# A change to a kernel

A Trainium2 kernel in Tile. Each change is traced through the code before it is run; then its result is given, and at the end why.

## The inputs

The reference program's inputs, by name, type and shape:

~~~text
x: float32 [384, 1024]
src: int32 [6528]
dst: int32 [6528]
edge_type_5: int32 [6528]
L0_gnn_edge_type_weights: float32 [4]
L0_gnn_wq: float32 [1024, 1024]
L0_gnn_bq: float32 [1024]
L0_gnn_wk: float32 [1024, 1024]
L0_gnn_bk: float32 [1024]
L0_gnn_wv: float32 [1024, 1024]
L0_gnn_bv: float32 [1024]
L0_gnn_wiq: float32 [1024, 1024]
L0_gnn_biq: float32 [1024]
L0_gnn_wik: float32 [1024, 1024]
L0_gnn_bik: float32 [1024]
L0_gnn_wiv: float32 [1024, 1024]
L0_gnn_biv: float32 [1024]
L0_gnn_wo: float32 [1024, 1024]
L0_gnn_bo: float32 [1024]
~~~

## The kernel

This version passes the check below.

~~~python
from contextlib import ExitStack
import concourse.bass as bass
import concourse.tile as tile
from concourse import mybir
from concourse.masks import make_identity
from concourse._compat import with_exitstack
F32 = mybir.dt.float32
F32R = mybir.dt.float32r
I32 = mybir.dt.int32
F16 = mybir.dt.float16
PSC = 32768.0
BF16 = mybir.dt.bfloat16
AF = mybir.ActivationFunctionType
OP = mybir.AluOpType
AX = mybir.AxisListType
N, D, NT, KT, NP = 384, 1024, 3, 8, 8
E = 6528
EC = E // 128
CELLS = N * N
EPS = 1e-5
@with_exitstack
def gnn_kernel(ctx: ExitStack, tc: tile.TileContext, x, edges, erows, etw, wq, wk, wv, wiq, wik, wiv, wo,
               bcol, bo, out):
    nc = tc.nc
    const = ctx.enter_context(tc.tile_pool(name="const", bufs=1))
    big = ctx.enter_context(tc.tile_pool(name="big", bufs=1))
    wpool = ctx.enter_context(tc.tile_pool(name="wpool", bufs=4))
    work = ctx.enter_context(tc.tile_pool(name="work", bufs=2))
    psum = ctx.enter_context(tc.tile_pool(name="psum", bufs=2, space=bass.MemoryType.PSUM))
    dram = ctx.enter_context(tc.tile_pool(name="dram", bufs=1, space=bass.MemoryType.DRAM))
    ctx.enter_context(tc.manual_schedule())
    EB = 6
    NTAB, RNG = 3, EC // 3
    JI = [0, 1, 3, 5, 8, 11, 14, RNG]
    DETECTS = (0, 3, 6, 2, 2, 2, 4, 4, 4, 2, 2, 2, 2, 2, 2, 2)
    ACT, DVE, POOL, SP = nc.scalar, nc.vector, nc.gpsimd, nc.sync
    def bank(tag):
        return psum.tile([128, 512], F32, tag=tag, name=tag, bufs={"g": 3, "a": 1, "s": 4}[tag])
    def home(tag, dtype=F32, n=KT * N):
        return big.tile([128, n], dtype, tag=tag, name=tag)
    chunks = [(n, m) for n in ("v", "q", "k") for m in range(8)]
    chunks += [("iv", j) for j in range(8)]
    for p in range(8):
        chunks += [("iq", p), ("ik", p)]
    chunks += [("o", k) for k in range(8)]
    NCH = len(chunks)
    W = {"v": wv, "q": wq, "k": wk, "iq": wiq, "ik": wik, "iv": wiv, "o": wo}
    units = [[0], [1], [2], [3], [4, 5], [6, 7]] + [[c, c + 1] for c in range(8, 32, 2)]
    unit_of = {c: i for i, u in enumerate(units) for c in u}
    WO = NCH - 8
    raw, whl = {}, {}
    def load(w):
        if w < NCH:
            n, m = chunks[w]
            raw[w] = wpool.tile([128, D], F32, tag="raw", name="raw", bufs=8)
            SP.dma_start(raw[w], W[n][m])
    cols = const.tile([128, 200], F32, name="cols")
    ncol = [0]
    def col(n=1):
        c = ncol[0]
        ncol[0] += n
        return cols[:, c:c + n]
    l1 = const.tile([128, 56], F32, name="l1")
    l1h = l1.bitcast(BF16).rearrange("p (c two) -> p c two", two=2)[:, :, 1]
    t_u, u_u, e_u, pw = col(18), col(18), col(18), col(4)
    u_g = {n: col() for n in ("iq", "ik", "o")}
    t_g = {n: col() for n in ("iq", "ik", "o")}
    def wscale(w):
        n = chunks[w][0]
        if n in u_g:
            return u_g[n]
        return u_u[:, unit_of[w]:unit_of[w] + 1]
    def planes_of(w):
        t = wpool.tile([128, 2, D], F16, tag="whl", name="whl", bufs=8)
        whl[w] = t[:, 0, :], t[:, 1, :]
    def hi(w, eng=None, c=slice(0, D)):
        if w < NCH:
            if w not in whl:
                planes_of(w)
            if eng is None:
                ACT.activation(whl[w][0][:, c], raw[w][:, c], AF.Copy, scale=wscale(w))
            else:
                eng.tensor_scalar(whl[w][0][:, c], raw[w][:, c], wscale(w), None, op0=OP.mult)
    def lo(w, eng=None, c=slice(0, D)):
        if w < NCH:
            (eng or DVE).scalar_tensor_tensor(whl[w][1][:, c], raw[w][:, c], wscale(w), whl[w][0][:, c],
                                              op0=OP.mult, op1=OP.subtract)
    def own_sum(c):
        planes_of(c)
        ACT.activation(whl[c][1].bitcast(BF16), raw[c], AF.Abs, accum_out=l1[:, c:c + 1])
    def pow2(dst, src, floor):
        DVE.tensor_scalar(dst.bitcast(I32), src.bitcast(I32), 0x7F800000, None, op0=OP.bitwise_and)
        DVE.tensor_scalar(dst, dst, floor, 2.0 ** -14, op0=OP.max, op1=OP.mult)
    def bound_mm(i):
        ps = bank("s")
        for j, c in enumerate(units[i]):
            nc.tensor.matmul(ps[:, 0:1], ones.to_broadcast([128, 128]), l1h[:, c:c + 1],
                             start=(j == 0), stop=(j == len(units[i]) - 1))
        return ps
    def bound_scale(i, ps):
        t, u, e = (a[:, i:i + 1] for a in (t_u, u_u, e_u))
        pow2(t, ps[:, 0:1], 1.0e-30)
        DVE.reciprocal(u, t)
        DVE.tensor_scalar(e, t, 2.0 ** -10, None, op0=OP.mult)
    scans = [(n, m) for n in ("iq", "ik", "o") for m in range(8)]
    sbuf = {}
    def scan_load(i):
        if 0 <= i < 24:
            n, m = scans[i]
            sbuf[i] = wpool.tile([128, D], F32, tag="scan", name="scan", bufs=3)
            SP.dma_start(sbuf[i], W[n][m])
    def scan_sum(i):
        if 0 <= i < 24:
            t = sbuf.pop(i)
            ACT.activation(t, t, AF.Abs, accum_out=l1[:, 32 + i:33 + i])
    xall = home("F", n=NT * D)
    xt = [xall[:, t * D:(t + 1) * D] for t in range(NT)]
    xna = home("D", n=NT * D)
    xn = [xna[:, t * D:(t + 1) * D] for t in range(NT)]
    ert = work.tile([128, N], F32, tag="e", name="er", bufs=EB)
    er = ert[:, :2 * EC].bitcast(I32)
    bc = const.tile([128, 48], F32, name="bc")
    ew = const.tile([128, 4], F32, name="ew")
    ed = const.tile([128, 3 * EC], I32, name="ed")
    SP.dma_start(xt[0], x[0:128, :])
    load(0)
    SP.dma_start(xt[1], x[128:256, :])
    SP.dma_start(xt[2], x[256:384, :])
    SP.dma_start(er, erows)
    load(1)
    SP.dma_start(ed, edges)
    SP.dma_start(bc, bcol)
    SP.dma_start(ew, etw.partition_broadcast(128))
    for c in range(2, 7):
        load(c)
    ident = const.tile([128, 128], F32, name="ident")
    make_identity(nc, ident)
    upper = const.tile([128, 128], F32, name="upper")
    epsc, sq, dump, onec = (col() for _ in range(4))
    w8 = col(12)
    ones = onec.bitcast(BF16)[:, 0:1]
    EPSC = 2.0 ** -22
    DVE.memset(epsc, EPS * EPSC)
    ACT.activation(sq, epsc, AF.Sqrt)
    edge = const.tile([128, 4, EC], F32, name="edge")
    key, cnt, val = (edge[:, c, :] for c in range(3))
    idx = edge[:, 3, :].bitcast(I32)
    tmpe = ed.bitcast(F32).rearrange("p (a c) -> p a c", a=3)
    tabs = [dram.tile([CELLS + 128, 1], F32, name=f"tab{g}") for g in range(NTAB)]
    ma = const.tile([128, NT, N], F32, name="ma")
    krow = dram.tile([EC, 128], F32, name="krow")
    zero = work.tile([128, N], F32, tag="e", name="zero", bufs=EB)
    mbt = {}
    def mask_consts():
        POOL.memset(ones, 1.0)
        POOL.memset(upper, 1.0)
        POOL.affine_select(upper, upper, pattern=[[1, 128]], compare_op=OP.is_gt, fill=0.0, base=0,
                           channel_multiplier=-1)
        POOL.iota(dump.bitcast(I32), pattern=[[0, 1]], base=CELLS, channel_multiplier=1)
        POOL.tensor_copy(w8[:, 8:9], dump.bitcast(I32))
        POOL.memset(zero, 0.0)
    def mask_fill():
        POOL.memset(ma, -3.0e38)
        for j in range(NT):
            POOL.tensor_scalar(ma[:, j, j * 128:(j + 1) * 128], ident, 3.0e38, -3.0e38, op0=OP.mult, op1=OP.add)
    def table_clear(g):
        SP.dma_start(tabs[g][:CELLS, :].rearrange("(j p m) o -> p j (m o)", p=128, m=N),
                     zero[:, None, :].to_broadcast([128, NT, N]))
    def mask_keys():
        POOL.tensor_copy(ed.bitcast(F32), ed)
        POOL.tensor_scalar(tmpe[:, 0, :], tmpe[:, 0, :], float(N), None, op0=OP.mult)
        POOL.tensor_tensor(key, tmpe[:, 0, :], tmpe[:, 1, :], OP.add)
    def softplus_a():
        DVE.tensor_scalar(w8[:, 0:4], ew, 0.0, None, op0=OP.max)
        DVE.scalar_tensor_tensor(w8[:, 4:8], ew, -1.0, ew, op0=OP.mult, op1=OP.min)
    def softplus_b():
        ACT.activation(w8[:, 4:8], w8[:, 4:8], AF.Exp)
        ACT.activation(w8[:, 4:8], w8[:, 4:8], AF.Ln, bias=1.0)
        ACT.activation(sq, epsc, AF.Exp)
    def softplus_c():
        DVE.tensor_tensor(w8[:, 4:8], w8[:, 4:8], w8[:, 0:4], OP.add)
        DVE.tensor_scalar(w8[:, 4:8], w8[:, 4:8], 8.0, 1.0e-37, op0=OP.mult, op1=OP.max)
    def mask_values():
        t, ty = tmpe[:, 0, :], tmpe[:, 2, :]
        POOL.tensor_scalar(val, ty, 0.0, w8[:, 7:8], op0=OP.is_equal, op1=OP.mult)
        for i in range(4):
            POOL.tensor_scalar(t, ty, float(i + 1), w8[:, 4 + i:5 + i], op0=OP.is_equal, op1=OP.mult)
            POOL.tensor_tensor(val, val, t, OP.add)
    krt = work.tile([128, N], F32, tag="e", name="kr", bufs=EB)
    kf = ert[:, :2 * EC]
    def key_rows():
        POOL.tensor_copy(kf, er)
        POOL.tensor_scalar(kf[:, :EC], kf[:, :EC], float(N), None, op0=OP.mult)
        POOL.tensor_tensor(krt[:, :EC], kf[:, :EC], kf[:, EC:], OP.add)
        SP.dma_start(krow.rearrange("c j -> (c j)").rearrange("(p e) -> p e", p=128), krt[:, :EC])
    rows = {}
    PA = 6
    sc_order = [r * RNG + j for j in range(RNG) for r in range(NTAB)]
    def parts(g):
        return [(r * RNG + g * PA, min(r * RNG + (g + 1) * PA, (r + 1) * RNG)) for r in range(NTAB)]
    krv = {}
    def key_load(g, s):
        if s == 0:
            krv[g] = work.tile([128, 2 * NT * N], F32, tag="pt", name="rows")
        c0, c1 = parts(g)[s]
        dst = krv[g][:, s * PA * 128:(s * PA + c1 - c0) * 128]
        for c in range(c0, c1):
            rows[c] = krv[g][:, (s * PA + c - c0) * 128:(s * PA + c - c0 + 1) * 128]
        SP.dma_start(dst, krow[c0:c1, :].rearrange("c j -> (c j)").partition_broadcast(128))
    def mask_base():
        for j in range(NT):
            d = work.tile([128, N], F32, tag="e", name="d", bufs=EB)
            POOL.tensor_tensor(d[:, :128], ident, w8[:, 7:8].to_broadcast([128, 128]), OP.mult)
            blk = ma[:, j, j * 128:(j + 1) * 128]
            POOL.tensor_tensor(blk, blk, d[:, :128], OP.add)
    def mask_detect(c):
        jk = work.tile([128, 128], BF16, tag="junk", name="junk", bufs=2)
        DVE.scalar_tensor_tensor(jk, rows[c], key[:, c:c + 1], upper,
                                 op0=OP.is_equal, op1=OP.mult, accum_out=cnt[:, c:c + 1])
    def mask_index(j0, j1):
        k, n, i, t0 = (a.rearrange("p (r j) -> p r j", r=NTAB)[:, :, j0:j1] for a in (key, cnt, idx, tmpe[:, 0, :]))
        DVE.scalar_tensor_tensor(t0, n, 2.0 * CELLS, k, op0=OP.mult, op1=OP.add)
        DVE.tensor_scalar(i, t0, w8[:, 8:9], None, op0=OP.min)
    nde, nsc = [0], [0]
    def detects(n):
        for i in range(nde[0], min(EC, nde[0] + n)):
            mask_detect(sc_order[i])
            if i + 1 == NTAB * JI[1]:
                mask_index(JI.pop(0), JI[0])
            nde[0] = i + 1
    def scatters(n):
        for i in range(nsc[0], min(EC, nsc[0] + n)):
            c = sc_order[i]
            POOL.indirect_dma_start(out=tabs[c // RNG],
                                    out_offset=bass.IndirectOffsetOnAxis(ap=idx[:, c:c + 1], axis=0),
                                    in_=val[:, c:c + 1], in_offset=None)
            nsc[0] = i + 1
    def mask_load(g):
        assert nsc[0] == EC
        if g % 2 == 0:
            mbt["t"] = work.tile([128, 2, NT, N], F32, tag="pt", name="mbs")
        mbt[g] = mbt["t"][:, g % 2, :, :]
        POOL.dma_start(mbt[g], tabs[g][:CELLS, :].rearrange("(j p m) o -> p j (m o)", p=128, m=N))
    def mask_select(g):
        DVE.copy_predicated(ma, mbt[g].bitcast(I32), mbt[g])
    hT = home("A", F16, 2 * KT * N).rearrange("p (a k n) -> p a k n", a=2, k=KT)
    lnt = work.tile([128, N], F32, tag="e", name="lnt", bufs=EB)
    lps = {}
    def lcol(t, i, n=1):
        return lnt[:, 24 * t + i:24 * t + i + n]
    def ln_stats(t):
        st = lnt[:, 80 + 12 * t:92 + 12 * t]
        for h in range(2):
            DVE.bn_stats(st[:, 6 * h:6 * h + 6], xt[t][:, h * 512:(h + 1) * 512])
        DVE.bn_aggr(lcol(t, 0, 2), st.rearrange("p (a b) -> p a b", a=2))
    def ln_root(t):
        ACT.activation(lcol(t, 2), lcol(t, 1), AF.Sqrt, bias=epsc, scale=EPSC)
        ACT.activation(lcol(t, 3), lcol(t, 1), AF.Identity, bias=epsc, scale=EPSC)
    def ln_rstd(t):
        root, vq, inv, rstd = (lcol(t, i) for i in (2, 3, 4, 5))
        DVE.reciprocal(inv, root)
        DVE.scalar_tensor_tensor(root, vq, inv, root, op0=OP.mult, op1=OP.add)
        DVE.reciprocal(rstd, root)
        DVE.tensor_scalar(lcol(t, 6), lcol(t, 0), rstd, -1.0, op0=OP.mult, op1=OP.mult)
    def ln_norm(t, c0, c1, eng):
        src, dst = xt[t][:, c0:c1], xn[t][:, c0:c1]
        if eng is ACT:
            ACT.activation(dst, src, AF.Identity, bias=lcol(t, 6), scale=lcol(t, 5))
        else:
            eng.tensor_scalar(dst, src, lcol(t, 0), lcol(t, 5), op0=OP.subtract, op1=OP.mult)
    def ln_turn(t, half):
        ps = lps[t, half] = bank("s" if t < 2 else "ga"[half])
        for j in range(4):
            k = half * 4 + j
            nc.tensor.transpose(ps[:, j * 128:(j + 1) * 128], xn[t][:, k * 128:(k + 1) * 128], ident)
    def hblk(t, half, s):
        return hT[:, s, half * 4:half * 4 + 4, t * 128:(t + 1) * 128]
    def ln_hi(t, half, eng=ACT):
        ps = lps[t, half].rearrange("p (k n) -> p k n", k=4)
        if eng is ACT:
            ACT.activation(hblk(t, half, 0), ps, AF.Relu)
        else:
            eng.tensor_scalar(hblk(t, half, 0), ps, 0.0, None, op0=OP.max)
    def ln_lo(t, half):
        DVE.scalar_tensor_tensor(hblk(t, half, 1), lps[t, half].rearrange("p (k n) -> p k n", k=4), 0.0,
                                 hblk(t, half, 0), op0=OP.max, op1=OP.subtract)
    def warm(n):
        for i in range(n):
            ps = bank("g")
            nc.tensor.transpose(ps[:, :128], ident, ident)
    mask_consts()
    warm(20)
    ln_stats(0)
    ln_root(0)
    ln_rstd(0)
    ln_norm(0, 0, 512, DVE)
    ln_norm(0, 512, D, POOL)
    own_sum(0)
    ln_turn(0, 0)
    ln_turn(0, 1)
    ln_stats(1)
    ln_root(1)
    b0 = bound_mm(0)
    ln_rstd(1)
    ln_norm(1, 0, 512, ACT)
    ln_norm(1, 512, D, POOL)
    ln_hi(0, 0)
    bound_scale(0, b0)
    ln_hi(0, 1)
    ln_stats(2)
    ln_root(2)
    ln_turn(1, 0)
    ln_turn(1, 1)
    hi(0, DVE, slice(0, 512))
    hi(0, DVE, slice(512, D))
    ln_rstd(2)
    ln_norm(2, 0, 512, DVE)
    ln_norm(2, 512, D, ACT)
    ln_hi(1, 0)
    ln_hi(1, 1)
    own_sum(1)
    key_rows()
    for s in range(NTAB):
        key_load(0, s)
    ln_turn(2, 0)
    ln_turn(2, 1)
    lo(0, c=slice(0, 512))
    lo(0, c=slice(512, D))
    ln_hi(2, 0, DVE)
    ln_hi(2, 1)
    ln_lo(0, 0)
    ln_lo(1, 0)
    ln_lo(0, 1)
    ln_lo(1, 1)
    ln_lo(2, 0)
    ln_lo(2, 1)
    b1 = bound_mm(1)
    bound_scale(1, b1)
    hi(1)
    lo(1)
    softplus_a()
    softplus_b()
    mask_keys()
    def mm3(ps, lhi, llo, rhi, rlo, first, last):
        nc.tensor.matmul(ps, lhi, rhi, start=first, stop=False)
        nc.tensor.matmul(ps, lhi, rlo, start=False, stop=False)
        nc.tensor.matmul(ps, llo, rhi, start=False, stop=last)
    def colmm(ps, w, src, k):
        h, l = whl[w]
        mm3(ps[:, :N], h[:, k * 128:(k + 1) * 128], l[:, k * 128:(k + 1) * 128],
            src[:, 0, k, :], src[:, 1, k, :], k == 0, k == KT - 1)
    vkF = home("B").rearrange("p (k n) -> p k n", k=KT)
    vT = home("C", F16, 2 * KT * N).rearrange("p (a k n) -> p a k n", a=2, k=KT)
    qT = home("E", F16, 2 * KT * N).rearrange("p (a k n) -> p a k n", a=2, k=KT)
    fl = {"v": vkF, "k": vkF}
    pl = {"v": vT, "q": qT}
    BI = {"q": 0, "k": 1, "v": 2, "iq": 3, "ik": 4, "iv": 5}
    amax = {n: col(8) for n in "vqk"}
    top = {n: col() for n in "vqk"}
    t_x, u_x, B_x, a_x = ({n: col() for n in "vqk"} for _ in range(4))
    bsum = col(3)
    smx8 = col(8)
    ba = {"q": col(8), "k": col(8)}
    t_A, u_A, t_out, nscale, cc, smx = (col() for _ in range(6))
    sA, bA = col(8), col(8)
    def bias(n):
        return bc[:, BI[n] * 8:BI[n] * 8 + 8]
    def evict(n, m, w, ps):
        ACT.activation(fl[n][:, m, :], ps[:, :N], AF.Identity, bias=bias(n)[:, m:m + 1],
                       scale=e_u[:, unit_of[w]:unit_of[w] + 1])
    def absmax(n, m):
        (DVE if (n, m) in AMX else POOL).tensor_reduce(amax[n][:, m:m + 1], fl[n][:, m, :], axis=AX.X, op=OP.max, apply_absolute_value=True)
    AMX = {(n, m) for n in "vqk" for m in range(8)}
    def x_top(n):
        DVE.tensor_reduce(top[n], amax[n], axis=AX.X, op=OP.max)
    def x_turn(n):
        ps = bank("s")
        nc.tensor.transpose(ps[:, :128], top[n].to_broadcast([128, 128]), ident)
        return ps
    def x_scale(n, ps):
        DVE.tensor_reduce(top[n], ps[:, :128], axis=AX.X, op=OP.max)
        pow2(t_x[n], top[n], 1.0e-3)
        DVE.reciprocal(u_x[n], t_x[n])
    def x_hi(n, k):
        DVE.tensor_scalar(pl[n][:, 0, k, :], fl[n][:, k, :], u_x[n], None, op0=OP.mult)
    def x_lo(n, k):
        DVE.scalar_tensor_tensor(pl[n][:, 1, k, :], fl[n][:, k, :], u_x[n], pl[n][:, 0, k, :],
                                 op0=OP.mult, op1=OP.subtract)
    def bias_sums():
        for i, n in enumerate(("iq", "ik", "iv")):
            ACT.activation(smx8, bias(n), AF.Abs, accum_out=bsum[:, i:i + 1])
    def bias_mm():
        ps = bank("s")
        nc.tensor.matmul(ps[:, 0:3], ones.to_broadcast([128, 128]),
                         bsum.bitcast(BF16).rearrange("p (c two) -> p c two", two=2)[:, :, 1], start=True, stop=True)
        DVE.tensor_copy(bsum, ps[:, 0:3])
    def g_mm(n):
        i = 32 + 8 * ("iq", "ik", "o").index(n)
        ps = bank("s")
        nc.tensor.matmul(ps[:, 0:8], ones.to_broadcast([128, 128]), l1h[:, i:i + 8], start=True, stop=True)
        return ps
    def g_scale(n, ps):
        DVE.tensor_reduce(smx, ps[:, 0:8], axis=AX.X, op=OP.max)
        if n != "o":
            i = "qk".index(n[1])
            DVE.tensor_scalar(B_x[n[1]], u_x[n[1]], 2.0 ** -15, None, op0=OP.mult)
            DVE.scalar_tensor_tensor(smx, bsum[:, i:i + 1], B_x[n[1]], smx, op0=OP.mult, op1=OP.add)
        pow2(t_g[n], smx, 1.0e-30 if n == "o" else 1.0e-3)
        DVE.reciprocal(u_g[n], t_g[n])
        if n != "o":
            DVE.scalar_tensor_tensor(a_x[n[1]], u_x[n[1]], 2.0 ** -15, u_g[n], op0=OP.mult, op1=OP.mult)
            DVE.tensor_scalar(ba[n[1]], bias(n), a_x[n[1]], None, op0=OP.mult)
    def common_scale():
        DVE.tensor_tensor(cc, a_x["q"], a_x["k"], OP.mult)
        DVE.reciprocal(nscale, cc)
        DVE.tensor_scalar(nscale, nscale, -0.125, None, op0=OP.mult)
    def mask_scale(j):
        DVE.tensor_scalar(ma[:, j, :], ma[:, j, :], cc, -3.0e38, op0=OP.mult, op1=OP.max)
    U0 = unit_of[24]
    bob = {}
    def ao_scale():
        DVE.tensor_reduce(smx, t_u[:, U0:U0 + 4], axis=AX.X, op=OP.max)
        DVE.tensor_scalar(smx, smx, t_x["v"], 2.0 ** 30, op0=OP.mult, op1=OP.mult)
        DVE.tensor_tensor(smx, smx, bsum[:, 2:3], OP.add)
        pow2(t_A, smx, 1.0e-30)
        DVE.reciprocal(u_A, t_A)
        DVE.tensor_scalar(pw[:, 0:1], u_A, t_x["v"], None, op0=OP.mult)
        for i in range(2):
            DVE.tensor_scalar(sA[:, i:8:2], t_u[:, U0:U0 + 4], pw[:, 0:1], None, op0=OP.mult)
        DVE.tensor_scalar(bA, bias("iv"), u_A, None, op0=OP.mult)
    def out_scale():
        DVE.tensor_tensor(t_out, t_A, t_g["o"], OP.mult)
    own_at = {0: [2], 1: [3, 4], 2: [5, 6], 3: [7, 8], 4: [9]}
    hi_at = {1: [2], 2: [3], 3: [4, 5], 4: [6], 5: [7]}
    bnd_at = {(0, 6): 2, (1, 3): 3, (2, 3): 4, (3, 3): 5, (5, 1): 6}
    for c in range(10, 32):
        own_at[c - 5] = [c]
    for c in range(8, 34):
        hi_at[c - 2] = [c]
    for i in range(7, len(units)):
        bnd_at[units[i][0] - 3, 1] = i
    SCAN0 = 8
    pend, post = [], []
    def flush(q):
        while q:
            q.pop(0)()
    def slot_head(w):
        flush(pend)
        for c in hi_at.get(w, []):
            hi(c)
        for c in own_at.get(w, []):
            own_sum(c)
        scan_sum(w - SCAN0)
        for c in hi_at.get(w, []):
            lo(c)
        flush(post)
        load(w + 7)
        scan_load(w - SCAN0 + 3)
    def slot_mid(w, k):
        if (w, k) in bnd_at:
            bound_scale(bnd_at[w, k], bound_mm(bnd_at[w, k]))
    X_AT = {9: "v", 17: "q", 25: "k"}
    PL_AT = {}
    for i in range(8):
        PL_AT.setdefault(10 + i, []).append(("v", i))
    for n, s in (("q", 18), ("k", 26)):
        for i in range(8):
            PL_AT.setdefault(s + (i if i < 4 else 4 + (i - 4) // 2), []).append((n, i))
    def slot_extra(w):
        if w in X_AT:
            x_top(X_AT[w])
        for n, k in PL_AT.get(w, []):
            x_hi(n, k)
            x_lo(n, k)
        if w == 0:
            softplus_c()
            mask_values()
        if w < NTAB:
            table_clear(w)
        if 3 <= w < 6:
            key_load(1, w - 3)
        if 9 <= w < 12:
            key_load(2, w - 9)
        if w == 13:
            mask_fill()
        if w == 16:
            mask_base()
        if w == 6:
            bias_sums()
        if w < 24:
            detects(DETECTS[w] if w < 16 else 2)
        if w >= 3:
            scatters(2)
        if w >= 29:
            mask_load(w - 29)
        if w == 29:
            bob["b"] = wpool.tile([128, D], F32, tag="scan", name="scan", bufs=3)
            SP.dma_start(bob["b"], bo.partition_broadcast(128))
        if w >= 31:
            for t in range(NT):
                POOL.tensor_tensor(xt[t], xt[t], bob["b"], OP.add)
    def slot_pe(w, k):
        slot_mid(w, k)
        if w == 7 and k == 3:
            bias_mm()
        if k == 5 and w in X_AT:
            ps = x_turn(X_AT[w])
            post.append(lambda: x_scale(X_AT[w], ps))
        if k == 5 and w == 18:
            ps = g_mm("iq")
            post.append(lambda: g_scale("iq", ps))
        if k == 5 and w == 26:
            ps = g_mm("ik")
            post.append(lambda: g_scale("ik", ps))
            post.append(common_scale)
        if k == 5 and w == 28:
            post.append(ao_scale)
    w = 0
    for n in ("v", "q", "k"):
        if n == "q":
            fl["q"] = home("D").rearrange("p (k n) -> p k n", k=KT)
        for m in range(8):
            slot_head(w)
            slot_extra(w)
            ps = bank("g")
            if w == 0:
                al = (0, N)
                for a, b, ks, (n0, n1) in ((0, 0, range(KT), (0, 256)), (0, 0, range(KT), (256, N)),
                                           (1, 0, range(4), al), (0, 1, range(4), al), (1, 0, range(4, KT), al),
                                           (0, 1, range(4, KT), al)):
                    for k in ks:
                        nc.tensor.matmul(ps[:, n0:n1], whl[0][a][:, k * 128:(k + 1) * 128], hT[:, b, k, n0:n1],
                                         start=(a == b == k == n0 == 0), stop=(b == 1 and k == KT - 1))
                slot_pe(w, 6)
            else:
                for k in range(KT):
                    colmm(ps, w, hT, k)
                    slot_pe(w, k)
            pend.append(lambda n=n, m=m, w=w, ps=ps: (evict(n, m, w, ps), absmax(n, m)))
            w += 1
    pl["k"] = home("A", F16, 2 * KT * N).rearrange("p (a k n) -> p a k n", a=2, k=KT)
    vhl = home("D", F16, NT * 2 * NP * 2 * 64).rearrange("p (t h s d) -> p t h s d", t=NT, h=2 * NP, s=2)
    def v2_evict(u, t, ps):
        a = ps[:, :256].rearrange("p (a b) -> p a b", a=4)
        h, l = (vhl[:, t, 4 * u:4 * u + 4, s, :] for s in range(2))
        ACT.activation(h, a, AF.Copy, scale=2.0 ** -15)
        DVE.scalar_tensor_tensor(l, a, 2.0 ** -15, h, op0=OP.mult, op1=OP.subtract)
    for u in range(4):
        for t in range(NT):
            ps = bank("g")
            for k in range(KT):
                if (t, k) in ((0, 0), (1, 4)):
                    slot_head(w + t)
                    slot_extra(w + t)
                h, l = (a[:, k % 4 * 256:k % 4 * 256 + 256] for a in whl[w + k // 4])
                mm3(ps[:, :256], vT[:, 0, k, t * 128:(t + 1) * 128], vT[:, 1, k, t * 128:(t + 1) * 128], h, l,
                    k == 0, k == KT - 1)
                if t != 1:
                    slot_pe(w + t // 2, k)
            pend.append(lambda u=u, t=t, ps=ps: v2_evict(u, t, ps))
            if t == 1:
                flush(pend)
        w += 2
    kT = pl["k"]
    aoT = home("B", F16, 2 * KT * N).rearrange("p (a k n) -> p a k n", a=2, k=KT)
    qk2 = {}
    gps = {}
    tasks, early = [], pend
    now = [-1]
    W0 = w
    def qk_evict(w):
        n, p = chunks[w]
        g = n[1]
        f = work.tile([128, N], F32, tag="f", name="f", bufs=2)
        ACT.activation(f, gps.pop(w)[:, :N], AF.Identity, bias=ba[g][:, p:p + 1], scale=2.0 ** -15)
        t = qk2[g, p] = work.tile([128, 2, N], F16, tag=g + "2", name=g + "2", bufs=3)
        DVE.tensor_copy(t[:, 0, :], f)
        DVE.tensor_tensor(t[:, 1, :], f, t[:, 0, :], OP.subtract)
    LOPOOL = ()
    def qk_head(w):
        hi(w + 2)
        lo(w + 2, POOL if w + 2 in LOPOOL else None)
        load(w + 7)
    def fill_qk():
        nonlocal w
        for p in range(8):
            for n in ("iq", "ik"):
                tasks.append(lambda w=w: qk_head(w))
                if now[0] < 0:
                    flush(early)
                    flush(tasks)
                gps[w] = bank("g")
                for k in range(KT):
                    colmm(gps[w], w, qT if n == "iq" else kT, k)
                    if now[0] < 0:
                        more(w, k)
                    yield 3
                early.append(lambda w=w: qk_evict(w))
                w += 1
    def more(w, k):
        if k == 1 and w - W0 < 3:
            mask_select(w - W0)
        if k == 4 and w - W0 == 2:
            for j in range(NT):
                mask_scale(j)
        if k == 5 and w == W0 + 2:
            ps = g_mm("o")
            early.append(lambda: g_scale("o", ps))
            early.append(out_scale)
    OT = [(0, 0), (0, 1), (1, 0), (1, 1), (2, 0), (2, 1)]
    oacc = {}
    def omm(a, k, c=(0, 512)):
        t, h = OT[a]
        hh, ll = (z[:, h * 512 + c[0]:h * 512 + c[1]] for z in whl[WO + k])
        mm3(oacc[a][:, c[0]:c[1]], aoT[:, 0, k, t * 128:(t + 1) * 128], aoT[:, 1, k, t * 128:(t + 1) * 128],
            hh, ll, k == 0, k == KT - 1)
    def o_step(k):
        return 3 * k + 9
    def wo_head(k):
        hi(WO + k)
        lo(WO + k)
        load(WO + k + 5)
    def fill_o():
        for k in range(2, 8):
            tasks.append(lambda k=k: wo_head(k))
        for k in range(7):
            for a in range(3):
                while now[0] < o_step(k):
                    yield 0
                if k == 0:
                    oacc[a] = bank("g")
                omm(a, k)
                yield 4
    J = 24
    ma_t = [ma[:, t, :] for t in range(NT)]
    sps, es, sts, pls, avs, aof = {}, {}, {}, {}, {}, {}
    ptv = []
    def pt_setup():
        for _ in range(2):
            f = work.tile([128, 2 * NT * N], F32, tag="pt", name="pt").bitcast(F16)
            ptv.extend(f[:, j * 6 * N:(j + 1) * 6 * N].rearrange("p (c n) -> p c n", c=6) for j in range(2))
    def do_S(j):
        p, t = divmod(j, 3)
        q, k = qk2["q", p], qk2["k", p]
        sps[j] = [bank("s"), bank("s")]
        for i, (a, b) in enumerate(((0, 0), (0, 1), (1, 0))):
            for o in range(2):
                r = slice(o * 64, o * 64 + 64)
                nc.tensor.matmul(sps[j][o][:, :N], q[r, a, t * 128:(t + 1) * 128], k[r, b, :],
                                 start=(i == 0), stop=(i == 2))
    def do_ttr(j, o):
        if o == 0:
            sts[j] = work.tile([128, 8], F32, tag="st", name="st", bufs=5)
            es[j] = [work.tile([128, N], F32, tag="e", name="e", bufs=EB) for _ in range(2)]
        DVE.tensor_tensor_reduce(es[j][o], sps[j][o][:, :N], ma_t[j % 3], nscale, 3.0e38, OP.add, OP.min,
                                 sts[j][:, o:o + 1])
    def do_exp(j, o):
        s = sts[j]
        ACT.activation(es[j][o], es[j][o], AF.Exp, bias=s[:, o:o + 1], scale=-1.0, accum_out=s[:, 2 + o:3 + o])
    def do_norm(j):
        DVE.reciprocal(sts[j][:, 4:6], sts[j][:, 2:4])
        DVE.tensor_scalar(sts[j][:, 4:6], sts[j][:, 4:6], PSC, None, op0=OP.mult)
    def do_hi(j, o):
        if o == 0:
            pls[j] = [work.tile([128, 2, N], F16, tag="pp", name="pp", bufs=6) for _ in range(2)]
        ACT.activation(pls[j][o][:, 0, :], es[j][o], AF.Copy, scale=sts[j][:, 4 + o:5 + o])
    def do_lo(j, o):
        DVE.scalar_tensor_tensor(pls[j][o][:, 1, :], es[j][o], sts[j][:, 4 + o:5 + o], pls[j][o][:, 0, :],
                                 op0=OP.mult, op1=OP.subtract)
    def do_turn(j, o):
        p, t = divmod(j, 3)
        SP.dma_start_transpose(ptv[(2 * p + o) % 4][:, :, t * 128:(t + 1) * 128],
                               pls[j][o].rearrange("p a n -> p (a n)"))
    TERMS = ((0, 0), (1, 0), (0, 1))
    def do_av(p):
        ps = avs[p] = bank("a")
        for k in range(3):
            for j, (sv, sp) in enumerate(TERMS):
                for o in range(2):
                    h = 2 * p + o
                    nc.tensor.matmul(ps[o * 64:o * 64 + 64, :N], vhl[:, k, h, sv, :], ptv[h % 4][:, 3 * sp + k, :],
                                     start=(k == 0 and j == 0), stop=(k == 2 and j == 2))
    def do_ao(p):
        f = aof[p] = work.tile([128, N], F32, tag="aof", name="aof")
        ACT.activation(f, avs.pop(p)[:, :N], AF.Identity, scale=sA[:, p:p + 1], bias=bA[:, p:p + 1])
        ACT.activation(aoT[:, 0, p, :], f, AF.Copy)
        (DVE if p == 7 else POOL).tensor_tensor(aoT[:, 1, p, :], f, aoT[:, 0, p, :], OP.subtract)
    gens = [fill_qk(), fill_o()]
    credit = [0.0]
    def fill(n):
        credit[0] += n
        while credit[0] > 0 and gens:
            try:
                c = next(gens[0])
            except StopIteration:
                gens.pop(0)
                continue
            if c == 0:
                credit[0] = 0.0
                return
            credit[0] -= c
    PRE, RATE = 84, 16
    fill(PRE)
    pt_setup()
    AVLAG = 5
    for j in range(J + 4):
        now[0] = j
        if j < J:
            do_S(j)
        fill(RATE / 2)
        if 0 <= j - AVLAG and (j - AVLAG) % 3 == 0 and (j - AVLAG) // 3 < 8:
            do_av((j - AVLAG) // 3)
        fill(RATE / 2)
        flush(early)
        if 0 <= j - 1 < J:
            for o in range(2):
                do_hi(j - 1, o)
        if j < J:
            do_ttr(j, 0)
            do_ttr(j, 1)
        if 0 <= j - 1 < J:
            for o in range(2):
                do_lo(j - 1, o)
        if j < J:
            do_exp(j, 0)
            do_exp(j, 1)
            do_norm(j)
        if 0 <= j - AVLAG and (j - AVLAG) % 3 == 0 and (j - AVLAG) // 3 < 8:
            do_ao((j - AVLAG) // 3)
        if 0 <= j - 1 < J:
            for o in range(2):
                do_turn(j - 1, o)
        flush(tasks)
    while gens:
        now[0] = 999
        fill(999)
    def finish(a, c=(0, 512)):
        t, h = OT[a]
        y = xall[:, t * D + h * 512 + c[0]:t * D + h * 512 + c[1]]
        DVE.scalar_tensor_tensor(y, oacc[a][:, c[0]:c[1]], t_out, y, op0=OP.mult, op1=OP.add)
        SP.dma_start(out[t * 128:(t + 1) * 128, h * 512 + c[0]:h * 512 + c[1]], y)
    for a in range(3, 6):
        oacc[a] = bank("s")
        for k in range(7):
            omm(a, k)
    for a in range(6):
        omm(a, 7)
        finish(a)
def kernel(x, src, dst, edge_type_5, L0_gnn_edge_type_weights, L0_gnn_wq, L0_gnn_bq, L0_gnn_wk, L0_gnn_bk,
           L0_gnn_wv, L0_gnn_bv, L0_gnn_wiq, L0_gnn_biq, L0_gnn_wik, L0_gnn_bik, L0_gnn_wiv, L0_gnn_biv,
           L0_gnn_wo, L0_gnn_bo):
    import numpy as np
    import concourse.bacc as bacc
    from concourse.bass_utils import run_bass_kernel_spmd
    def rows(w):
        return np.ascontiguousarray(np.asarray(w).reshape(8, 128, 8, 128).transpose(0, 3, 2, 1)).reshape(8, 128, 1024)
    def cols(w):
        return np.ascontiguousarray(np.asarray(w).T).reshape(8, 128, 1024)
    def units(w):
        t = np.ascontiguousarray(np.asarray(w).T).reshape(2, 4, 128, 4, 256)
        return np.ascontiguousarray(t.transpose(3, 0, 2, 1, 4)).reshape(8, 128, 1024)
    ins = {
        "x": np.asarray(x),
        "edges": np.ascontiguousarray(np.concatenate(
            [np.asarray(a).reshape(EC, 128).T for a in (src, dst, edge_type_5)], axis=1)),
        "erows": np.ascontiguousarray(np.concatenate([np.asarray(a).reshape(128, EC) for a in (src, dst)], axis=1)),
        "etw": np.asarray(L0_gnn_edge_type_weights),
        "wq": rows(L0_gnn_wq), "wk": rows(L0_gnn_wk), "wv": rows(L0_gnn_wv),
        "wiq": rows(L0_gnn_wiq), "wik": rows(L0_gnn_wik),
        "wiv": units(L0_gnn_wiv), "wo": cols(L0_gnn_wo),
        "bcol": np.ascontiguousarray(np.concatenate(
            [np.asarray(b).reshape(8, 128).T for b in (L0_gnn_bq, L0_gnn_bk, L0_gnn_bv, L0_gnn_biq, L0_gnn_bik, L0_gnn_biv)],
            axis=1)),
        "bo": np.asarray(L0_gnn_bo),
    }
    nc = bacc.Bacc("TRN2", target_bir_lowering=False, num_devices=1)
    arrays, args = {}, []
    for name, a in ins.items():
        arrays[f"in_{name}_dram"] = a
        args.append(nc.dram_tensor(f"in_{name}_dram", a.shape, mybir.dt.from_np(a.dtype), kind="ExternalInput").ap())
    args.append(nc.dram_tensor("out_0_dram", (N, D), F32, kind="ExternalOutput").ap())
    with tile.TileContext(nc) as tc:
        gnn_kernel(tc, *args)
    r = run_bass_kernel_spmd(nc, [arrays], core_ids=[0])
    return r.results[0]["out_0_dram"]
~~~

## The check

Each version is built for the chip and then run in the instruction-level simulator with its race detector on. The run must end, and the outputs must be finite and agree with the reference within bounds. A version can fail by a data race, a semaphore race, a deadlock, NaN or inf, wrong values, a read of memory that it has not written, or a refusal by the build. The simulator fills memory that was never written with NaN and refuses most reads of bytes that still belong to an earlier tile. Tile gives a tile its slot at its first write; tiles of one tag take their slots in the order in which the code first writes them, while other ready work may be reordered; a deadlock over slots is found when the kernel is built.

## Change 1, to the kernel above

~~~diff
--- before.py
+++ after.py
@@ -122,15 +122,14 @@
     bc = const.tile([128, 48], F32, name="bc")
     ew = const.tile([128, 4], F32, name="ew")
     ed = const.tile([128, 3 * EC], I32, name="ed")
-    SP.dma_start(xt[0], x[0:128, :])
+    SP.dma_start(ew, etw.partition_broadcast(128))
+    for t in range(NT):
+        SP.dma_start(xt[t], x[t * 128:(t + 1) * 128, :])
     load(0)
-    SP.dma_start(xt[1], x[128:256, :])
-    SP.dma_start(xt[2], x[256:384, :])
     SP.dma_start(er, erows)
     load(1)
     SP.dma_start(ed, edges)
     SP.dma_start(bc, bcol)
-    SP.dma_start(ew, etw.partition_broadcast(128))
     for c in range(2, 7):
         load(c)
     ident = const.tile([128, 128], F32, name="ident")
@@ -141,7 +140,7 @@
     ones = onec.bitcast(BF16)[:, 0:1]
     EPSC = 2.0 ** -22
     DVE.memset(epsc, EPS * EPSC)
-    ACT.activation(sq, epsc, AF.Sqrt)
+    ACT.activation(sq, epsc, AF.Exp)
     edge = const.tile([128, 4, EC], F32, name="edge")
     key, cnt, val = (edge[:, c, :] for c in range(3))
     idx = edge[:, 3, :].bitcast(I32)
@@ -176,7 +175,7 @@
     def softplus_b():
         ACT.activation(w8[:, 4:8], w8[:, 4:8], AF.Exp)
         ACT.activation(w8[:, 4:8], w8[:, 4:8], AF.Ln, bias=1.0)
-        ACT.activation(sq, epsc, AF.Exp)
+        ACT.activation(sq, epsc, AF.Sqrt)
     def softplus_c():
         DVE.tensor_tensor(w8[:, 4:8], w8[:, 4:8], w8[:, 0:4], OP.add)
         DVE.tensor_scalar(w8[:, 4:8], w8[:, 4:8], 8.0, 1.0e-37, op0=OP.mult, op1=OP.max)
@@ -289,57 +288,55 @@
             ps = bank("g")
             nc.tensor.transpose(ps[:, :128], ident, ident)
     mask_consts()
+    softplus_a()
+    softplus_b()
     warm(20)
     ln_stats(0)
     ln_root(0)
+    softplus_c()
     ln_rstd(0)
-    ln_norm(0, 0, 512, DVE)
-    ln_norm(0, 512, D, POOL)
-    own_sum(0)
+    ln_norm(0, 0, 512, ACT)
+    ln_norm(0, 512, D, DVE)
     ln_turn(0, 0)
     ln_turn(0, 1)
     ln_stats(1)
     ln_root(1)
-    b0 = bound_mm(0)
+    ln_hi(0, 0)
+    ln_hi(0, 1)
     ln_rstd(1)
     ln_norm(1, 0, 512, ACT)
-    ln_norm(1, 512, D, POOL)
-    ln_hi(0, 0)
-    bound_scale(0, b0)
-    ln_hi(0, 1)
+    ln_norm(1, 512, D, DVE)
+    warm(6)
+    ln_turn(1, 0)
+    ln_turn(1, 1)
     ln_stats(2)
     ln_root(2)
-    ln_turn(1, 0)
-    ln_turn(1, 1)
-    hi(0, DVE, slice(0, 512))
+    own_sum(0)
+    ln_rstd(2)
+    ln_norm(2, 0, 512, ACT)
+    ln_norm(2, 512, D, DVE)
+    ln_hi(1, 0)
+    b0 = bound_mm(0)
+    bound_scale(0, b0)
+    ln_hi(1, 1)
+    ln_turn(2, 0)
+    ln_turn(2, 1)
+    hi(0, None, slice(0, 512))
     hi(0, DVE, slice(512, D))
-    ln_rstd(2)
-    ln_norm(2, 0, 512, DVE)
-    ln_norm(2, 512, D, ACT)
-    ln_hi(1, 0)
-    ln_hi(1, 1)
+    ln_hi(2, 0)
+    ln_hi(2, 1, DVE)
+    lo(0, c=slice(0, 512))
+    lo(0, c=slice(512, D))
     own_sum(1)
     key_rows()
     for s in range(NTAB):
         key_load(0, s)
-    ln_turn(2, 0)
-    ln_turn(2, 1)
-    lo(0, c=slice(0, 512))
-    lo(0, c=slice(512, D))
-    ln_hi(2, 0, DVE)
-    ln_hi(2, 1)
     ln_lo(0, 0)
     ln_lo(1, 0)
+    ln_lo(2, 0)
     ln_lo(0, 1)
     ln_lo(1, 1)
-    ln_lo(2, 0)
     ln_lo(2, 1)
-    b1 = bound_mm(1)
-    bound_scale(1, b1)
-    hi(1)
-    lo(1)
-    softplus_a()
-    softplus_b()
     mask_keys()
     def mm3(ps, lhi, llo, rhi, rlo, first, last):
         nc.tensor.matmul(ps, lhi, rhi, start=first, stop=False)
@@ -431,8 +428,8 @@
     def out_scale():
         DVE.tensor_tensor(t_out, t_A, t_g["o"], OP.mult)
     own_at = {0: [2], 1: [3, 4], 2: [5, 6], 3: [7, 8], 4: [9]}
-    hi_at = {1: [2], 2: [3], 3: [4, 5], 4: [6], 5: [7]}
-    bnd_at = {(0, 6): 2, (1, 3): 3, (2, 3): 4, (3, 3): 5, (5, 1): 6}
+    hi_at = {0: [1], 1: [2], 2: [3], 3: [4, 5], 4: [6], 5: [7]}
+    bnd_at = {(0, 2): 1, (0, 6): 2, (1, 3): 3, (2, 3): 4, (3, 3): 5, (5, 1): 6}
     for c in range(10, 32):
         own_at[c - 5] = [c]
     for c in range(8, 34):
@@ -473,8 +470,9 @@
             x_hi(n, k)
             x_lo(n, k)
         if w == 0:
-            softplus_c()
             mask_values()
+        if w == 12:
+            ACT.activation(sq, epsc, AF.Exp)
         if w < NTAB:
             table_clear(w)
         if 3 <= w < 6:
@@ -525,13 +523,13 @@
             ps = bank("g")
             if w == 0:
                 al = (0, N)
-                for a, b, ks, (n0, n1) in ((0, 0, range(KT), (0, 256)), (0, 0, range(KT), (256, N)),
+                for i, (a, b, ks, (n0, n1)) in enumerate(((0, 0, range(KT), (0, 256)), (0, 0, range(KT), (256, N)),
                                            (1, 0, range(4), al), (0, 1, range(4), al), (1, 0, range(4, KT), al),
-                                           (0, 1, range(4, KT), al)):
+                                           (0, 1, range(4, KT), al))):
+                    slot_pe(w, i)
                     for k in ks:
                         nc.tensor.matmul(ps[:, n0:n1], whl[0][a][:, k * 128:(k + 1) * 128], hT[:, b, k, n0:n1],
                                          start=(a == b == k == n0 == 0), stop=(b == 1 and k == KT - 1))
-                slot_pe(w, 6)
             else:
                 for k in range(KT):
                     colmm(ps, w, hT, k)
@@ -708,9 +706,9 @@
         if j < J:
             do_S(j)
         fill(RATE / 2)
+        fill(RATE / 2)
         if 0 <= j - AVLAG and (j - AVLAG) % 3 == 0 and (j - AVLAG) // 3 < 8:
             do_av((j - AVLAG) // 3)
-        fill(RATE / 2)
         flush(early)
         if 0 <= j - 1 < J:
             for o in range(2):
~~~

### Trace

1. The diff, hunk by hunk.
   - Input DMAs: `ew` now goes first and the three `xt` tiles follow, all on the SP queue. Tiles `ew`, `xall`, `raw`.
   - Two dummy activations: `sq` from `epsc` becomes Exp at the start and Sqrt at the end of `softplus_b`.
   - Prologue: softplus moves to the front, the norms change engine, `warm(6)` is added, and `bound_mm(0)` moves below `ln_turn(1, *)`. `bound_mm(1)`, `bound_scale(1)`, `hi(1)` and `lo(1)` are removed. PSUM tags "s", "g" and "a".
   - Tables: `hi_at` gains `0: [1]` and `bnd_at` gains `(0, 2): 1`.
   - `slot_extra`: `softplus_c` leaves slot 0, and an Exp of `epsc` into `sq` joins slot 12.
   - The w == 0 matmul loop: `slot_pe(w, i)` with i from `enumerate` replaces `slot_pe(w, 6)`.
   - Main loop: both half fills come before `do_av`.

2. Input DMAs. Each destination and source is unchanged, and every reader comes later in program order: `softplus_a` reads `ew`, `ln_stats` reads `xt`. `load(0)` still allocates the first "raw" slot of 8. Closed by `SP.dma_start(ew, etw.partition_broadcast(128))`.

3. Does early softplus read unwritten bytes? `softplus_a` writes `w8[:, 0:4]` and `w8[:, 4:8]` from `ew`. `softplus_b` works in place on `w8[:, 4:8]`, and `softplus_c` reads both halves. `mask_values` in slot 0 reads `w8[:, 7:8]` after that. `w8[:, 8:9]` is written separately by `mask_consts`. The dummy activations read `epsc`, which `DVE.memset(epsc, EPS * EPSC)` writes. Closed.

4. Are the changed norm operands legal? `ln_norm(0, 0, 512, ACT)` takes `lcol(0, 6)` and `lcol(0, 5)`, both written in `ln_rstd(0)`. The DVE form takes `lcol(0, 0)` and `lcol(0, 5)`. `ln_hi(2, 1, DVE)` reads PSUM from VectorE, which the Trainium skill's PSUM page allows. Closed for operands. The bank slots are a separate matter.

5. Slots of tag "s". `bank` gives "s" four buffers. `ln_turn` uses `bank("s" if t < 2 else "ga"[half])`, so the x tiles 0 and 1 take four "s" tiles in all. Each lives until its last reader, and that is `ln_lo(t, half)`, which reads `lps[t, half]` a second time after `ln_hi`.
   - Before the change, first writes run: lps(0,0), lps(0,1), b0, lps(1,0), lps(1,1). The fifth can take b0's bank once `bound_scale(0, b0)` has read it. That read is on DVE before `ln_rstd(2)` and needs only b0, so it can finish.
   - After the change, first writes run: lps(0,0), lps(0,1), lps(1,0), lps(1,1), then b0 from `b0 = bound_mm(0)`. b0 is the fifth tile with four slots.

6. Can any of the four be free when b0 needs one? Their readers are `ln_hi(0,0)`, `ln_hi(0,1)`, `ln_hi(1,0)`, `ln_hi(1,1)` and the four `ln_lo` calls. All the `ln_lo` calls are written after `key_load`, far below `bound_scale(0, b0)`. So each of the four still has a reader ahead, and no slot is free at that point.

7. Is there a cycle? The kernel enters `tc.manual_schedule()`, which points to each engine keeping the written order.
   - PE: the first matmul of `bound_mm(0)` waits for a release of an "s" tile, the earliest being lps(0,0) through `ln_lo(0, 0)`.
   - DVE: `ln_lo(0, 0)` stands behind `bound_scale(0, b0)`. Its `pow2(t, ps[:, 0:1], 1.0e-30)` reads b0's bank and waits for that same matmul.
   - So PE waits for DVE and DVE waits for PE. A second path agrees: `lo(0)` on DVE, also ahead of `ln_lo(0, 0)`, needs `u_u[:, 0:1]` from `bound_scale(0)`.
   The cycle would be broken if `ln_lo(0, 0)` moved ahead of `bound_scale`. It needs only `ln_hi(0, 0)`, so a free reordering could do that, but manual scheduling speaks against it. The finding is a slot deadlock, met when the kernel is built.

8. `warm(6)` and the other banks. `warm` rotates "g" with transposes that have no reader, so those slots release when PE is done. `ln_turn(2, 0)` takes a "g" bank and `ln_turn(2, 1)` takes the "a" bank, as before. Nothing further arises there.

9. `hi_at` 0 against `bnd_at` (0, 2). `slot_head(0)` runs `hi(1)`, whose scale is `wscale(1)`, that is `u_u[:, 1:2]`. The only writer is `bound_scale(1, ...)`, now called from `slot_pe(0, 2)`, after `slot_head(0)`. The removed lines `b1 = bound_mm(1)` and `bound_scale(1, b1)` had covered it. So `hi(1)` and `lo(1)` would read a column of `cols` that nothing has written.

10. The w == 0 loop. The list has six entries, so i runs 0, 1, 2, 3, 4, 5. Key (0, 2) is hit at i = 2. Key (0, 6), which bounds unit 2, is never reached, because `slot_pe(w, 6)` is gone. Then `slot_head(1)` calls `hi(2)` with `u_u[:, 2:3]` unwritten, and `evict` for chunk 2 reads `e_u[:, 2:3]` unwritten. This is a second unwritten read, certain in any run that gets there.

11. Bound matmul inside the slot-0 accumulation: `bound_mm(1)` uses an "s" bank and the open group is in a "g" bank, so its `start` does not clear the open group's bits. Per the Trainium skill's PSUM page, a zero region is one bank by quadrants. Closed.

12. Slot 12 Exp: it writes `sq` from `epsc`, which is a harmless activation. `fill` merge: two fills of 8 in a row before `do_av` add the same credit. `do_av(0)` at j = 5 still follows the `do_turn` calls of j = 0 to 2, issued by j = 3. `fill_o` gates on `now[0] < o_step(k)`: k = 0 gives 9, and `do_ao(0)` is written at j = 5; k = 6 gives 27, and `do_ao(6)` is written at j = 23. Closed.

13. Weighing. Three faults stand. Steps 9 and 10 give unwritten reads, certain but met only once the program runs. Step 7 gives a slot cycle at b0, which the build meets before any simulation. If the builder did reorder `ln_lo` ahead, the unwritten `u_u[:, 1:2]` would be the first fault. The forecast is a deadlock over the "s" banks, with an unwritten read as the alternative.

Verdict before the run: it deadlocks (chance of passing: 2 in 100).

### Result

The version deadlocked.

~~~text
DeadlockException: Deadlock detected!
Tile s_244 (needed by I-245, InstMatmult from kernel.py::97) is waiting for a slot of tag 's' (without tag= or offset=, a tile's tag is its name) of pool 'psum' (bufs=4); all of that tag's slots are held by s_185, s_190, s_220, s_225.
Tile raw_352 (needed by I-353, InstDMACopy from kernel.py::56) is waiting for a slot of tag 'raw' (without tag= or offset=, a tile's tag is its name) of pool 'wpool' (bufs=8); all of that tag's slots are held by raw_101, raw_293, raw_86, raw_89, raw_93, raw_95, raw_97, raw_99.
If the tiles on a line above must be live at the same time, raise bufs= for their tag or give some of them another tag.
  line 780, in kernel: with tile.TileContext(nc) as tc:
~~~

## Trying a fix

Steps 5 to 7 found it: s_244 is b0, written by I-245, and s_185, s_190, s_220, s_225 are the four turned tiles; raw_352 is load(8), waiting behind lo(0). The repair must give b0 a free "g" bank, and also mend steps 9 and 10.

~~~diff
--- before.py
+++ after.py
@@ -93,5 +93,5 @@
         DVE.tensor_scalar(dst, dst, floor, 2.0 ** -14, op0=OP.max, op1=OP.mult)
     def bound_mm(i):
-        ps = bank("s")
+        ps = bank("s" if i else "g")
         for j, c in enumerate(units[i]):
             nc.tensor.matmul(ps[:, 0:1], ones.to_broadcast([128, 128]), l1h[:, c:c + 1],
@@ -429,6 +429,6 @@
         DVE.tensor_tensor(t_out, t_A, t_g["o"], OP.mult)
     own_at = {0: [2], 1: [3, 4], 2: [5, 6], 3: [7, 8], 4: [9]}
-    hi_at = {0: [1], 1: [2], 2: [3], 3: [4, 5], 4: [6], 5: [7]}
-    bnd_at = {(0, 2): 1, (0, 6): 2, (1, 3): 3, (2, 3): 4, (3, 3): 5, (5, 1): 6}
+    hi_at = {1: [2], 2: [3], 3: [4, 5], 4: [6], 5: [7]}
+    bnd_at = {(0, 2): 1, (0, 5): 2, (1, 3): 3, (2, 3): 4, (3, 3): 5, (5, 1): 6}
     for c in range(10, 32):
         own_at[c - 5] = [c]
@@ -528,4 +528,7 @@
                                            (0, 1, range(4, KT), al))):
                     slot_pe(w, i)
+                    if i == 2:
+                        hi(1)
+                        lo(1)
                     for k in ks:
                         nc.tensor.matmul(ps[:, n0:n1], whl[0][a][:, k * 128:(k + 1) * 128], hT[:, b, k, n0:n1],
~~~

At b0 the "g" tiles of warm have no reader, so a bank comes free without DVE; b0, ln_turn(2, 0) and slot 0 then fill exactly three. Bounds 1 and 2 take "s" banks after the ln_lo calls, and each scale is now written before its planes. The added risk is the tighter "g" count and a bound group inside the slot 0 group, in another bank. A further hidden ordering fault remains possible but looks unlikely. Chance of passing: 88 in 100.

The patched version passed the check.

The pass confirms that b0 in a "g" bank, planes of chunk 1 after its bound and unit 2 at `(0, 5)` work together; no run tested one alone, and the patched version was not run on a chip. The patch cures the fault. A "g" bank for b0 is one repair and not, as the try says, one that the repair must use: `own_sum(0)`, `bound_mm(0)` and `bound_scale(0, b0)` written ahead of `ln_turn(1, 0)` would again let the fifth "s" tile reuse b0's bank. The patch gives up `hi(1)` and `lo(1)` at the head of slot 0. Putting `bound_mm(1)` and `bound_scale(1, b1)` back before slot 0 would mend step 9 too.

## Why change 1 failed

The deciding rule comes from the code and the check's slot rule: a tile beyond its tag's count must not need a slot whose last reader is queued behind that tile's own consumer. Before the change b0 was written ahead of `ln_turn(1, 0)`, so the fifth "s" tile could reuse b0's bank.

The second rule is program order: a scale column of `u_u` has to be written by `bound_scale` before `hi` reads it, and a key of `bnd_at` works only if the loop reaches it.

On a chip. The build stops while the instructions are being ordered, so no program exists and nothing reaches a chip.

The trace in hindsight. Steps 5 to 7 decided it, and the result settles step 7's doubt about reordering: the builder did not move `ln_lo` ahead. Steps 9 and 10 hold as read from the code, but no run reached their unwritten reads, since the build stopped first. The patched version has neither, with `hi(1)` and `lo(1)` after `slot_pe(w, i)` at i = 2 and unit 2 at `(0, 5)`.

To carry over. When code is reordered under a manual schedule, list each tag's tiles in first-write order and check that no tile beyond the tag's count has to wait for a reader that is queued behind, or depends on, that tile's own consumer.
